# A change to a kernel

A Trainium2 kernel in raw Bass. Each change is traced through the code before it is run; then its result is given, and at the end why.

## The inputs

From the reference program:

~~~python
kernel_name = 'mk_perceiver_d2_seqx_r4_5b85a5'
~~~

The reference program's inputs, by name, type and shape:

~~~text
x: float32 [64, 64, 256]
ctx_1024: float32 [64, 256, 256]
mask_BxS2_ik0: int32 [64, 256]
L0_xattn_Wq: float32 [256, 256]
L0_xattn_bq: float32 [256]
L0_xattn_Wk: float32 [256, 256]
L0_xattn_bk: float32 [256]
L0_xattn_Wv: float32 [256, 256]
L0_xattn_bv: float32 [256]
L0_xattn_Wo: float32 [256, 256]
L0_xattn_bo: float32 [256]
L0_attn_context: float32 [2, 512, 192]
L0_attn_Wq: float32 [256, 1024]
L0_attn_Wk: float32 [192, 1024]
L0_attn_Wv: float32 [192, 1024]
L0_attn_Wout: float32 [1024, 256]
L0_attn_bout: float32 [256]
L0_ffn_ew: float32 [6, 3]
L0_ffn_act_w: float32 [6]
L0_ffn_We: float32 [20, 256, 256]
L0_ffn_be: float32 [20, 256]
L0_ffn_Wq: float32 [6, 256, 256]
L0_ffn_Wk: float32 [6, 256, 256]
L0_ffn_Wv: float32 [6, 256, 256]
L0_ffn_Wo: float32 [6, 256, 256]
L0_ffn_ln_g: float32 [256]
L0_ffn_ln_b: float32 [256]
L1_attn_A: float32 [16]
L1_attn_W_b: float32 [16, 256]
L1_attn_b_b: float32 [16]
L1_attn_W_c: float32 [256, 16]
L1_attn_b_c: float32 [256]
L1_attn_D: float32 [256]
L1_attn_W_t: float32 [1, 256]
L1_attn_b_t: float32 [1]
L1_attn_W_o: float32 [256, 256]
L1_attn_b_o: float32 [256]
L1_ffn_W_fc: float32 [1024, 256]
L1_ffn_b_fc: float32 [1024]
L1_ffn_A_fc: float32 [16, 256]
L1_ffn_B_fc: float32 [1024, 16]
L1_ffn_W_proj: float32 [256, 1024]
L1_ffn_b_proj: float32 [256]
L1_ffn_A_proj: float32 [16, 1024]
L1_ffn_B_proj: float32 [256, 16]
~~~

## The kernel

This version passes the check below. Parts that the changes do not touch are left out, as marked.

~~~python
from contextlib import ExitStack
import concourse.bass as bass
from concourse import mybir
F32 = mybir.dt.float32
I32 = mybir.dt.int32
ALU = mybir.AluOpType
ACT = mybir.ActivationFunctionType
AX = mybir.AxisListType
RMAX = bass.bass_isa.ReduceOp.max
P = 128
B, S, D = 64, 64, 256
TOK = B * S
CTX = 256
DH = D // P
BLK = 512
SUB = BLK // P
NBLK = TOK // BLK
# ... lines 18 to 23 stand in the diff
    for c in range(NODES):
        n_src = min(c + 1, PREV)
# ... lines 26 to 31 left out
class Memory:
    def __init__(self, nc, ctx, stage):
        self.nc, self.ctx, self.stage = nc, ctx, stage
        self.sems = []
    def sb(self, name, shape, dt=F32):
        return self.ctx.enter_context(self.nc.sbuf_tensor(f"{self.stage}_{name}", shape, dt))
    def ps(self, name, shape):
        return self.ctx.enter_context(self.nc.psum_tensor(f"{self.stage}_{name}", shape, F32))
    def sem(self, name):
        self.sems.append(self.nc.alloc_semaphore(f"{self.stage}_{name}"))
        return self.sems[-1]
# ... lines 43 to 61 left out
def keep_clock(pe, ident, bank, count):
    for _ in range(count):
        pe.transpose(bank[:, 0:P], ident[:, :], ident[:, :])
class BlockNorm:
    def __init__(self, mem, const, bank_pair, name="", eps="eps"):
        self.ident, self.mhalf, self.eps = const["ident"], const["mhalf"], const[eps]
        self.stats = mem.sb(name + "stats", [P, SUB, 6])
        self.cell = mem.sb(name + "cell", [P, 1])
        self.mean_var = mem.sb(name + "mean_var", [P, SUB, 2])
        self.var_eps = mem.sb(name + "var_eps", [P, SUB])
        self.rstd = mem.sb(name + "rstd", [P, SUB])
        self.xn = mem.sb(name + "xn", [P, SUB, D]) if bank_pair else None
        self.banks = bank_pair
        self.stats_ready = mem.sem(name + "stats_ready")
        self.var_ready = mem.sem(name + "var_ready")
        self.eps_added = mem.sem(name + "eps_added")
        self.rstd_ready = mem.sem(name + "rstd_ready")
        self.xn_ready = mem.sem(name + "xn_ready")
        self.turned = mem.sem(name + "turned")
        self.turn_copied = mem.sem(name + "turn_copied")
    def vector_stats(self, dve, n, x):
        for s in range(SUB):
            ins = dve.bn_stats(self.stats[:, s, :], x[:, s, :])
        ins.then_inc(self.stats_ready, 1)
        dve.wait_ge(self.stats_ready, n + 1)
        dve.memset(self.cell[:, :], 0.0)
        for s in range(SUB):
            ins = dve.bn_aggr(self.mean_var[:, s, :], self.stats[:, s, :])
        ins.then_inc(self.var_ready, 1)
    def gpsimd_rstd(self, pool, n):
        pool.wait_ge(self.var_ready, n + 1)
        pool.tensor_tensor(self.var_eps[:, :], self.mean_var[:, :, 1], self.eps[:, 0:SUB], ALU.add).then_inc(self.eps_added, 1)
        pool.wait_ge(self.eps_added, n + 1)
        pool.tensor_tensor(self.rstd[:, :], self.var_eps[:, :], self.mhalf[:, 0:SUB], ALU.pow).then_inc(self.rstd_ready, 1)
    def vector_apply(self, dve, n, x, has_last, xn=None):
        xn = self.xn if xn is None else xn
# ... lines 98 to 126 left out
class FfnWeights:
# ... lines 128 to 130 left out
    HI, LO = 0, 1
    NAMES = ("fc", "proj")
    def __init__(self, mem, const, W_fc, b_fc, A_fc, B_fc, W_proj, b_proj, A_proj, B_proj):
        F32R = mybir.dt.float32r
        self.ident = const["ident"]
        self.sources = (W_fc, b_fc, A_fc, B_fc, W_proj, b_proj, A_proj, B_proj)
        F, R = W_fc.shape[0], A_fc.shape[0]
        FT = F // P
        self.F, self.FT = F, FT
        self.x_all = mem.sb("x_all", [P, NBLK * SUB, D])
# ... lines 141 to 145 left out
        self.wT = {"fc": mem.sb("wT_fc", [P, DH, F]), "proj": mem.sb("wT_proj", [P, FT, D])}
# ... lines 147 to 152 left out
        self.scale = mem.sb("scale", [P, 2])
        self.inv_scale = mem.sb("inv_scale", [P, 2])
        self.w_split = {"fc": mem.sb("ws_fc", [P, 2, DH, F], F32R), "proj": mem.sb("ws_proj", [P, 2, FT, D], F32R)}
        self.w_loaded = {name: mem.sem(f"w_loaded_{name}") for name in self.NAMES}
# ... lines 157 to 179 left out
        FT, wq, wT = self.FT, self.wq, self.wT
# ... lines 181 to 191 left out
        wT, lora_a, lora_bT, w_split = self.wT, self.lora_a, self.lora_bT, self.w_split
# ... lines 193 to 300 left out
class WideFront:
    def __init__(self, mem, context, W_q, W_k, W_v, W_out, b_out):
        self.context, self.W_q, self.W_k, self.W_v, self.W_out, self.b_out = context, W_q, W_k, W_v, W_out, b_out
        F16 = mybir.dt.float16
        self.CP, self.CT, self.KEYS = context.shape
        self.CD = self.CP * self.CT
        KEYS = self.KEYS
        self.HEADS, self.DIM = W_q.shape[1] // P, P
        self.KB = KB = KEYS // P
        self.W_LOADS = 4 * 16
        self.x_all = mem.sb("x_all", [P, NBLK * SUB, D])
        self.out_bias = mem.sb("out_bias", [P, D])
        self.w_qo = mem.sb("w_qo", [P, 2, 2 * D])
        self.w_kv = mem.sb("w_kv", [self.CP, 2, 2, self.CT, self.DIM])
        self.parts = mem.sb("parts", [P, 2, 2, KEYS], F16)
        self.probT = mem.sb("probT", [P, 2, 2, 2, 2, KB, P], F16)
        self.c_sb = self.parts[0:self.CP, :, :, :].rearrange("p x a k -> p (x a k)").bitcast(F32).rearrange("p (t k) -> p t k", t=self.CT)
        self.w_v_all = self.probT[0:self.CP, 0, 0].rearrange("p s a k q -> p (s a k q)").bitcast(F32).rearrange("p (t i) -> p t i", t=self.CT)
        self.w_k_all = self.probT[0:self.CP, 0, 1].rearrange("p s a k q -> p (s a k q)").bitcast(F32).rearrange("p (t i) -> p t i", t=self.CT)
# ... lines 320 to 331 stand in the diff
            sp.dma_start(self.w_kv[:, par, at, :, :], w[:, col].rearrange("(t p) i -> p t i", p=self.CP)).then_inc(self.w_loaded[par], 16)
        sp.dma_start(self.w_qo[:, par, 0:D].rearrange("p (t i) -> p t i", i=self.DIM),
                     self.W_q[:, col].rearrange("(t p) i -> p t i", p=P)).then_inc(self.w_loaded[par], 16)
        sp.dma_start(self.w_qo[:, par, D:2 * D], self.W_out[col, :]).then_inc(self.w_loaded[par], 16)
    def load(self, sp):
        sp.dma_start(self.c_sb, self.context).then_inc(self.c_loaded, 16)
# ... lines 338 to 340 left out
        sp.dma_start(self.out_bias[:, :], self.b_out.partition_broadcast(P)).then_inc(self.bias_loaded, 16)
        self.weights(sp, 0, 1)
    def clear_top(self, dve):
        dve.memset(self.top[:, :], 0.0).then_inc(self.top_set, 1)
    def find_top(self, dve, m):
        dve.wait_ge(self.top_set, 1)
        if m == 0:
            dve.wait_ge(self.c_loaded, 16)
        else:
# ... lines 350 to 355 stand in the diff
        self.sources = (ew, act_w, W_pairs, b_columns)
        MAT = W_pairs.shape[2] // 2
# ... lines 358 to 363 left out
        self.w_loaded = mem.sem("w_loaded")
# ... lines 365 to 372 left out
def stage_masked_attention(nc, mem, const, front, common, x_in, ctx_in, mask_in, W_turned, b_columns, b_o):
    HEADS, DIM = 16, 16
    HALF_HEADS = P // DIM
    PAIRS = HEADS // 2
    KT = CTX // P
    UNITS = TOK // P
    STEPS = PAIRS
    PER_BATCH = STEPS // 2
    ROW, ROWS = 4, 2 * DIM
# ... lines 382 to 384 left out
    HI, LO = 0, 1
    PASSES = ((HI, HI), (HI, LO), (LO, HI))
    F32R = mybir.dt.float32r
    ident, mhalf = const["ident"], const["mhalf"]
    x_all = front.x_all
    score = [mem.ps(f"score{i}", [P, 512]) for i in range(ROW)]
# ... lines 391 to 403 stand in the diff
    mean_var = mem.sb("mean_var", [P, 2])
    var_eps = mem.sb("var_eps", [P, 1])
    rstd = mem.sb("rstd", [P, 1])
    xn = mem.sb("xn", [P, D])
    xnT = mem.sb("xnT", [P, DH, P])
    w_kv = mem.sb("w_kv", [P, 2, 2, DH, D], F32R)
# ... lines 410 to 414 left out
    prob = common[:, 0:2 * PAIRS * CTX].rearrange("p (b r c) -> p b r c", b=2, r=PAIRS)
# ... lines 416 to 418 left out
    probT = common[:, 2 * PAIRS * CTX:].rearrange("p (t i k q) -> p t i k q", t=STEPS, i=2, k=KT)
    parity = mem.sb("parity", [P, 2])
    oT = mem.sb("oT", [P, 2, DH, P])
    w_loaded = mem.sem("w_loaded")
# ... lines 423 to 429 left out
    stats_ready = mem.sem("stats_ready")
    var_ready = mem.sem("var_ready")
# ... lines 432 to 434 left out
    xn_ready = mem.sem("xn_ready")
# ... lines 436 to 438 left out
    ctx_split = mem.sem("ctx_split")
# ... lines 440 to 447 left out
    v_copied = mem.sem("v_copied")
# ... lines 449 to 461 left out
    y_ready = mem.sem("y_ready")
    block = mem.block()
    W_LOADS = 3
    Q, K, V, O = range(4)
# ... lines 466 to 505 left out
    def _(pool):
# ... lines 507 to 515 left out
            pool.tensor_tensor(var_eps[:, :], mean_var[:, 1:2], const["eps"][:, 0:1], ALU.add).then_inc(eps_added, 1)
            pool.wait_ge(eps_added, u + 1)
            pool.tensor_tensor(rstd[:, :], var_eps[:, :], mhalf[:, 0:1], ALU.pow).then_inc(rstd_ready, 1)
        def normalise(u, k):
            if positive(u):
                pool.wait_ge(in_turned, u)
            pool.wait_ge(rstd_ready, u + 1)
            pool.tensor_tensor(xn[:, :], x_of(u), mean_var[:, 0:1].to_broadcast([P, D]), ALU.subtract).then_inc(centred, 1)
            pool.wait_ge(centred, u + 1)
            pool.tensor_tensor(xn[:, :], xn[:, :], rstd[:, :].to_broadcast([P, D]), ALU.mult).then_inc(xn_ready, 1)
# ... lines 526 to 539 left out
        def body(u, k, first, last):
# ... lines 541 to 551 left out
            if not last and has_second(u):
                inverse_std(u + 2)
                normalise(u + 2, k)
# ... lines 555 to 560 stand in the diff
        pool.wait_ge(prep_step, 1)
        for part in (HI, LO):
            spread(0, 0, part)
        pool.wait_ge(w_loaded, 16 * W_LOADS)
        inverse_std(1)
        normalise(1, 1)
# ... lines 567 to 570 left out
    def _(pe):
        keep_clock(pe, ident, score[0], 24)
        pe.wait_ge(w_loaded, 16 * W_LOADS)
# ... lines 574 to 655 left out
        def body(u, k, first, last):
# ... lines 657 to 659 left out
                attend_batch(u - 1, 1 - k, 1)
# ... lines 661 to 667 stand in the diff
            turn_probs(u, 3)
# ... lines 669 to 706 left out
    def _(act):
# ... lines 708 to 720 left out
        def copy_q(v_):
# ... lines 722 to 724 left out
            for oh in range(DH):
                ins = act.activation(qT[:, HI, oh].rearrange("p b q -> p (b q)"), ring[1][:, oh * P:(oh + 1) * P], ACT.Identity, bias=bias[:, Q, oh:oh + 1])
# ... lines 727 to 733 left out
        def exp(u, t):
            b, s = t // PER_BATCH, t % PER_BATCH
            act.wait_ge(min_found, u * STEPS + t + 1)
            for i in range(2):
                p = s * 2 + i
                ins = act.activation(prob[:, b, p, :], prob[:, b, p, :], ACT.Exp, bias=row_min[:, b, p:p + 1], scale=-1.0,
# ... lines 740 to 746 left out
        def body(u, k, first, last):
# ... lines 748 to 759 left out
            exp(u, 6)
# ... lines 761 to 767 stand in the diff
                copy_v(u + 1, 1 - k, 0)
            copy_turned(u, 7)
            if not last:
                exp(u + 1, 2)
# ... lines 772 to 777 stand in the diff
        copy_k(0, 0, 0)
# ... lines 779 to 787 left out
    def _(dve):
# ... lines 789 to 824 left out
        def q_lo(v_):
            dve.wait_ge(q_hi, v_ + 1)
            for oh in range(DH):
                lo, hi = (qT[:, part, oh].rearrange("p b q -> p (b q)") for part in (LO, HI))
                ins = low_biased(lo, ring[1][:, oh * P:(oh + 1) * P], bias[:, Q, oh:oh + 1], hi)
# ... lines 830 to 846 left out
        def invert(u, t):
# ... lines 848 to 850 left out
            dve.reciprocal(inv_sum[:, b, two], row_sum[:, b, two]).then_inc(inv_ready, 1)
        def finish(u, k):
            dve.wait_ge(bias_added, u + 1)
            dve.wait_ge(y_mm, u + 2)
            dve.tensor_tensor(x_of(u), ring[0][:, 0:D], x_of(u), ALU.add).then_inc(y_ready, 1)
        def body(u, k, first, last):
            if not last:
                read_mask(u + 1, 1 - k)
            copy_turned(u, 0)
# ... lines 860 to 888 stand in the diff
            if not last:
                find_min(u + 1, 1 - k, 1)
                invert(u + 1, 0)
# ... lines 892 to 899 stand in the diff
        ln_stats(0, 0)
        dve.wait_ge(w_hi, 1)
        merge = "p n h o -> p n (h o)"
        low(w_kv[:, :, LO].rearrange(merge), wT[:, K:V + 1].rearrange(merge), w_kv[:, :, HI].rearrange(merge)).then_inc(w_lo, 1)
        ctx_lo(0, 0)
        read_mask(0, 0)
        dve.wait_ge(w_loaded, 16 * W_LOADS)
        dve.tensor_copy(oT[:, 0], bias[:, V, :].unsqueeze(2).to_broadcast([P, DH, P])).then_inc(prep_step, 1)
# ... lines 908 to 913 stand in the diff
        ln_stats(1, 1)
# ... lines 915 to 921 left out
        pick(UNITS - 1, 1, 1)
        finish(UNITS - 1, 1)
# ... lines 924 to 930 stand in the diff
    FIRST_QUERY, FIRST_SCORES = 2, (4, 5)
    W_LOADS = front.W_LOADS
    KV = 4
    HI, LO = 0, 1
    PASSES = ((HI, HI), (HI, LO), (LO, HI))
# ... lines 936 to 945 stand in the diff
    pv_ps = mem.ps("pv", [P, HALF])
    misc_ps = mem.ps("misc", [P, 512])
    pv_banks = (pv_ps, turn_ps[0][:, 0:HALF])
# ... lines 949 to 961 stand in the diff
    row_max = mem.sb("row_max", [P, 2])
# ... lines 963 to 995 stand in the diff
    bias_added = mem.sem("bias_added")
# ... lines 997 to 1008 left out
    inv_ready = mem.sem("inv_ready")
# ... lines 1010 to 1019 stand in the diff
    y_ready = mem.sem("y_ready")
# ... lines 1021 to 1052 left out
    def xn_of(n):
        return xn_front[:, n] if n < FRONT else xn_ahead
# ... lines 1055 to 1058 left out
    def first_bank(i):
        return score[:, i // 2, i % 2 * 512:(i % 2 + 1) * 512]
    @block.sync
    def _(sp):
# ... lines 1063 to 1084 left out
        def store(n):
            sp.wait_ge(y_added, n * 2 + ((HEADS - 1) * NBLK + 1) * 2)
            sp.dma_start(block_rows(x_out[n * BLK:(n + 1) * BLK, :]), x_all[:, n * SUB:(n + 1) * SUB, :]).then_inc(y_stored, 16)
        for h in range(HEADS):
            for n in range(NBLK):
                unit(h // 2, h % 2, n, n % 2, "close" if n == NBLK - 1 and h + 1 < HEADS else "mid")
        for n in (NBLK - 2, NBLK - 1):
            store(n)
# ... lines 1093 to 1113 stand in the diff
            if s >= 2:
                pool.wait_ge(turned[LO][s - 2], u * 16 + 16)
            elif not isinstance(u, int) or u >= 1:
                pool.wait_ge(turned[LO][s + 2], u * 16)
            pool.tensor_tensor(parts[:, s % 2, LO, :], prob[:, s % 2, :], parts[:, s % 2, HI, :], ALU.subtract).then_inc(part_lo, 1)
        for u in range(NBLK):
# ... lines 1120 to 1126 stand in the diff
                take_rest(u, s)
    @block.tensor
    def _(pe):
        def kv(par, i, bank):
            if i < 2:
                for j, (a, b) in enumerate(PASSES):
                    for c in range(CT):
                        mm = pe.matmul(bank, w_kv_split[:, par, a, 0, c, :], cT[:, b, c, i * 512:(i + 1) * 512],
                                       start=(j == 0 and c == 0), stop=(j == 2 and c == CT - 1))
            else:
                for k in range(KB // 2):
                    kb = (i - 2) * (KB // 2) + k
                    for j, (a, b) in enumerate(PASSES):
                        for c in range(CT):
                            mm = pe.matmul(bank[:, k * DIM:(k + 1) * DIM], cT[:, a, c, kb * P:(kb + 1) * P], w_kv_split[:, par, b, 1, c, :],
                                           start=(j == 0 and c == 0), stop=(j == 2 and c == CT - 1))
            mm.then_inc(kv_ready, 1)
# ... lines 1144 to 1180 left out
        def unit(pair, par, n, u_par, edge):
# ... lines 1182 to 1186 left out
            for s in range(SUB):
# ... lines 1188 to 1214 left out
                if edge in KV_AT and s < 2:
                    i = KV_AT[edge][s]
                    if s == 0:
                        pe.wait_ge(kv_w_lo, h * 2 + 4)
                        pe.wait_ge(y_added, u * 2 - 2)
                    pe.wait_ge(kv_lo, (h + 1) * KV + i)
                    kv(1 - par, i, misc_ps[:, :])
                if edge != "first" and s >= 2:
                    if edge in KV_AT and s == 2:
# ... lines 1224 to 1246 stand in the diff
        pe.wait_ge(kv_lo, KV)
        pe.wait_ge(q_lo, 1)
# ... lines 1249 to 1253 left out
        for hf in range(2):
            half = UNITS * 2 - 2 + hf
            pe.wait_ge(y_added, half)
            project_out(half, hf, 1)
    @block.scalar
    def _(act):
# ... lines 1260 to 1268 stand in the diff
        def query_hi(u, u_par):
# ... lines 1270 to 1282 stand in the diff
        def output_hi(half, hf):
            act.wait_ge(pv_ready, half + 3)
            act.activation(oT[:, hf, HI, :], pv_banks[hf][:, :], ACT.Copy, scale=v_up).then_inc(o_hi, 1)
# ... lines 1286 to 1301 left out
        def unit(pair, par, n, u_par, edge):
            h, u = head_and_unit(pair, par, n)
            g = u * SUB
            ahead = block_ahead(pair, par, n)
            for s in range(SUB):
# ... lines 1307 to 1320 left out
                if s == 0 and ahead is not None:
                    normalise(ahead)
                if edge != "first" and s == 1:
                    output_hi(u * 2 - 2, 0)
                if edge in KV_AT and s < 2:
                    i = KV_AT[edge][s]
# ... lines 1327 to 1349 stand in the diff
        take_leading(0, 0)
        walk(act, unit)
        for hf in range(2):
            output_hi(UNITS * 2 - 2 + hf, hf)
    @block.vector
    def _(dve):
        def low(dst, src, hi):
            return dve.tensor_tensor(dst, src, hi.bitcast(F32), ALU.subtract)
        def weights_lo(count, par):
            dve.wait_ge(w_hi, count)
# ... lines 1360 to 1370 stand in the diff
        def query_lo(u, u_par):
            dve.wait_ge(q_hi, u + 1)
            dve.scalar_tensor_tensor(qT[:, u_par, LO, :], query_ps[:, :], Q_DOWN, qT[:, u_par, HI, :], ALU.mult, ALU.subtract).then_inc(q_lo, 1)
# ... lines 1374 to 1377 left out
        def add_output(half, hf, n, u_par):
            dve.wait_ge(y_ready, half + 1)
            for s in range(hf * 2, hf * 2 + 2):
                x = x_all[:, rows(n * SUB + s, 1), :].rearrange("p s d -> p (s d)")
                ins = dve.scalar_tensor_tensor(x, misc_ps[:, s % 2 * D:(s % 2 + 1) * D], inv_sum[:, u_par, s:s + 1], x, ALU.mult, ALU.add)
            ins.then_inc(y_added, 1)
# ... lines 1384 to 1392 left out
        def unit(pair, par, n, u_par, edge):
# ... lines 1394 to 1396 left out
            ahead = block_ahead(pair, par, n)
            for s in range(SUB):
# ... lines 1399 to 1407 left out
                if s >= 2 and ahead is not None:
                    turned_lo(ahead, s - 2, query_ps)
                if s == 0 and edge != "last":
                    query_lo(u + 1, 1 - u_par)
# ... lines 1412 to 1423 stand in the diff
                    add_output(u * 2 - 1, 1, block_before, 1 - u_par)
# ... lines 1425 to 1427 left out
        def turned_lo(n, t, bank):
# ... lines 1429 to 1482 stand in the diff
        walk(dve, unit)
        for hf in range(2):
            output_lo(UNITS * 2 - 2 + hf, hf)
            add_output(UNITS * 2 - 2 + hf, hf, NBLK - 1, 1)
def stage_cell(nc, mem, const, front, x_in, W_own, ln_g, ln_b, x_out):
    HEADS = 8
    DIM = D // HEADS
    ROW = HEADS // DH
# ... lines 1491 to 1493 left out
    ident = const["ident"]
# ... lines 1495 to 1497 left out
    HI, LO = 0, 1
    PASSES = ((HI, HI), (HI, LO), (LO, HI))
    F32R = mybir.dt.float32r
    MAT = DH * D
    EDGE_AT, OUT_AT, FUSED_AT, SET = 0, MAT, 2 * MAT, 5 * MAT
    score = [mem.ps(f"score{i}", [P, 512]) for i in range(ROW)]
    ring = [mem.ps(f"ring{i}", [P, 512]) for i in range(2)]
# ... lines 1505 to 1519 left out
    xn = mem.sb("xn", [P, 2, SUB, D])
# ... lines 1521 to 1523 left out
    prob = front.common[:, 0:2 * ROW * BLK].rearrange("p (x r t) -> p x r t", x=2, r=ROW)
    probT = front.common[:, 2 * ROW * BLK:3 * ROW * BLK].rearrange("p (r t) -> p r t", r=ROW)
# ... lines 1526 to 1532 left out
    w_loaded, raw_loaded = front.w_loaded, front.raw_loaded
# ... lines 1534 to 1565 left out
    y_ready = mem.sem("y_ready")
    y_stored = [mem.sem(f"y_stored{i}") for i in range(2)]
    block = mem.block()
    W_LOADS = 3
    PAIRS = 3 * NODES
# ... lines 1571 to 1586 left out
    EARLY = ROW // 2
    RING_SLOT, RING_LAST, RING_END, RING_AHEAD = 6, 8, 6, 2 * DH + EARLY
    LATE_AT, EARLY_AT, Q_AT = 0, ROW - EARLY, ROW
# ... lines 1590 to 1645 left out
        for X in range(2):
# ... lines 1647 to 1684 left out
        def turn_input(blk, X, banks=score):
# ... lines 1686 to 1699 left out
        def project_k(c, X, halves=range(DH)):
# ... lines 1701 to 1868 left out
        def copy_input(proj, X, banks=score):
# ... lines 1870 to 1872 left out
        def copy_k(proj, c, halves=range(DH)):
# ... lines 1874 to 1980 left out
        for X in range(2):
# ... lines 1982 to 1984 left out
        def normalise(blk, X, turned):
            dve.wait_ge(x_loaded, (blk + 1) * 16)
            norm.vector_stats(dve, blk, x_ln)
            if turned is not None:
                dve.wait_ge(proj_ready, turned)
            norm.vector_apply(dve, blk, x_ln, False, xn[:, X])
        def low(dst, src, hi, bias=None):
# ... lines 1992 to 2025 left out
        def input_rest(blk, X, banks=score):
# ... lines 2027 to 2111 left out
def stage_context_attention(nc, mem, const, x_in, ctx_even, ctx_odd, x_out):
    PAIR = 2 * S
    UNITS = TOK // PAIR
    NBUF = 8
    KT = CTX // P
    ident, mhalf = const["ident"], const["mhalf"]
    x_sb = mem.sb("x", [P, NBUF, D])
    HALF = 2 * KT * D
    ctx_both = mem.sb("ctx", [P, NBUF // 2, 3 * HALF])
    stats = mem.sb("stats", [P, 2, 6])
    cell = mem.sb("cell", [P, 1])
    mean_var = mem.sb("mean_var", [P, NBUF, 2])
    var_eps = mem.sb("var_eps", [P, 2, 1])
    rstd = mem.sb("rstd", [P, NBUF, 1])
    xn = mem.sb("xn", [P, 2, D])
# ... lines 2127 to 2129 left out
    neg_max = mem.sb("neg_max", [P, 2])
    prob = mem.sb("prob", [P, 2, CTX])
    row_sum = mem.sb("row_sum", [P, 2])
    inv_sum = mem.sb("inv_sum", [P, 2])
    probT = mem.sb("probT", [P, 2, KT, P])
# ... lines 2135 to 2141 left out
    var_ready = mem.sem("var_ready")
    stats_ready = mem.sem("stats_ready")
    eps_added = mem.sem("eps_added")
    rstd_ready = mem.sem("rstd_ready")
    xn_ready = mem.sem("xn_ready")
# ... lines 2147 to 2157 left out
    y_ready = mem.sem("y_ready")
# ... lines 2159 to 2172 left out
        at = 0 if even(k) else HALF
# ... lines 2174 to 2204 left out
            pool.tensor_tensor(var_eps[:, k % 2, :], mean_var[:, k, 1:2], const["eps"][:, 0:1], ALU.add).then_inc(eps_added, 1)
# ... lines 2206 to 2367 left out
def stage_scan(nc, mem, const, ffn, x_in, A, W_b, b_b, W_c, b_c, D_skip, W_t, b_t, W_o, b_o):
# ... lines 2369 to 2371 left out
    EARLY = 4
    HI, LO = 0, 1
# ... lines 2374 to 2376 left out
    ident = const["ident"]
    bank = [mem.ps(f"bank{i}", [P, 512]) for i in range(8)]
# ... lines 2379 to 2396 left out
    x_all = ffn.x_all
# ... lines 2398 to 2404 left out
    w_loaded = mem.sem("w_loaded")
# ... lines 2406 to 2421 left out
    y_ready = mem.sem("y_ready")
# ... lines 2423 to 2588 left out
        def stats_of(n):
            if isinstance(n, int) and n < EARLY:
                dve.wait_ge(x_loaded[n], 16)
            else:
                dve.wait_ge(rest_loaded, 16)
            norm.vector_stats(dve, n, of_block(n))
# ... lines 2595 to 2653 left out
def stage_ffn(nc, mem, const, ffn, x_out):
    F, FT = ffn.F, ffn.FT
    HI, LO = 0, 1
    PASSES = ((HI, HI), (HI, LO), (LO, HI))
    F32R = mybir.dt.float32r
    bank = [mem.ps(f"bank{i}", [P, 512]) for i in range(8)]
    turn_banks, fc_banks, out_banks = bank[0:2], bank[2:6], bank[6:8]
    norm = BlockNorm(mem, const, turn_banks)
    x_all, w_split, fc_bias = ffn.x_all, ffn.w_split, ffn.fc_bias
# ... lines 2663 to 2671 left out
    y_ready = mem.sem("y_ready")
# ... lines 2673 to 2749 left out
        def normalise(n):
            norm.vector_stats(dve, n, of_block(n))
            norm.vector_apply(dve, n, of_block(n), not isinstance(n, int) or n > 0)
# ... lines 2753 to 2788 left out
        mem = Memory(nc, outer, "const")
        const = {"ident": mem.sb("ident", [P, P])} | {n: mem.sb(n, [P, 8]) for n in ("mhalf", "eps", "eps_cell")}
# ... lines 2791 to 2822 left out
    ctx = a.pop("ctx_1024").reshape(B // 2, 2, CTX // P, P, D).transpose(0, 3, 1, 2, 4).reshape(B // 2, P, -1)
# ... lines 2824 to 2852 left out
~~~

## The check

Each version is built for the chip and then run in the instruction-level simulator with its race detector on. The run must end, and the outputs must be finite and agree with the reference within bounds. A version can fail by a data race, a semaphore race, a deadlock, NaN or inf, wrong values, a read of memory that it has not written, or a refusal by the build. The simulator fills memory that was never written with NaN and refuses most reads of bytes that still belong to an earlier tile.

## Change 1, to the kernel above

~~~diff
--- before.py
+++ after.py
@@ -18,6 +18,7 @@
 LN_EPS = 1e-5
 CELL_EPS = 1e-6
 NODES, PREV = 6, 5
+WIDE_SHARP = 1.5
 def cell_edges():
     edge, source = [], []
     first_edge = 0
@@ -320,12 +321,47 @@
         self.w_q_all = self.probT[:, 1, 1].rearrange("p s a k q -> p (s a k q)").bitcast(F32).rearrange("p (t i) -> p t i", t=DH)
         self.top_row = self.probT[0:4, 1, 0].rearrange("p s a k q -> p (s a k q)").bitcast(F32)[:, 0:P]
         self.top = mem.sb("top", [P, 4])
+        self.cT_home = mem.sb("cT", [P, 2, self.CT, KEYS], F16)
+        self.prob = mem.sb("prob", [P, 2, KEYS])
+        self.w_split_home = mem.sb("w_split", [P, 4 * KEYS], F16)
+        self.cT = self.cT_home[0:self.CP]
+        halves = 8 * self.CT * self.DIM
+        self.w_kv_split = self.w_split_home[0:self.CP, 0:halves].rearrange("p (x a w t i) -> p x a w t i", x=2, a=2, w=2, t=self.CT)
+        self.w_q_split = self.w_split_home[:, halves:halves + 4 * D].rearrange("p (x a i) -> p x a i", x=2, a=2)
+        self.xn_front = self.prob[:, :, :].rearrange("p x (s d) -> p x s d", d=D)
+        self.stats = mem.sb("stats", [P, NBLK * SUB, 6])
+        self.mean_var = mem.sb("mean_var", [P, NBLK * SUB, 2])
+        self.var_eps = mem.sb("var_eps", [P, NBLK * SUB])
+        self.neg_mean = mem.sb("neg_mean", [P, NBLK * SUB])
+        self.rstd = mem.sb("rstd", [P, NBLK * SUB])
+        self.shift = mem.sb("shift", [P, NBLK * SUB])
+        self.all_top = mem.sb("all_top", [4, 1])
+        self.up = mem.sb("up", [P, 4])
+        self.down = mem.sb("down", [P, 4])
+        self.qk_up = mem.sb("qk_up", [P, 2])
+        self.s_up = mem.sb("s_up", [P, 2])
+        self.v_up = mem.sb("v_up", [P, 1])
         self.c_loaded = mem.sem("c_loaded")
         self.bias_loaded = mem.sem("bias_loaded")
         self.w_loaded = [mem.sem(f"w_loaded{i}") for i in range(2)]
         self.all_loaded = mem.sem("all_loaded")
         self.top_set = mem.sem("top_set")
         self.top_found = mem.sem("top_found")
+        self.top_turned = mem.sem("top_turned")
+        self.top_spread = mem.sem("top_spread")
+        self.top_shared = mem.sem("top_shared")
+        self.scale_step = mem.sem("scale_step")
+        self.c_hi = mem.sem("c_hi")
+        self.c_lo = mem.sem("c_lo")
+        self.kv_w_hi = mem.sem("kv_w_hi")
+        self.kv_w_lo = mem.sem("kv_w_lo")
+        self.stats_ready = mem.sem("stats_ready")
+        self.var_ready = mem.sem("var_ready")
+        self.var_step = mem.sem("var_step")
+        self.shift_ready = mem.sem("shift_ready")
+        self.xn_ready = mem.sem("xn_ready")
+    C_AT, V_AT, K_AT, Q_AT = (slice(m, m + 1) for m in range(4))
+    TOP = 2.0 ** 14
     def weights(self, sp, pair, par):
         col = rows((pair * 2 + par) * self.DIM, self.DIM)
         for at, w in ((0, self.W_k), (1, self.W_v)):
@@ -350,6 +386,71 @@
             dve.wait_ge(self.all_loaded, 48)
         of = (self.c_sb, self.w_v_all, self.w_k_all, self.w_q_all)[m]
         dve.tensor_reduce(self.top[0:of.shape[0], m:m + 1], of, AX.XY, ALU.max, apply_absolute_value=True).then_inc(self.top_found, 1)
+    def tensor_turn_top(self, pe, bank, ident):
+        pe.wait_ge(self.top_found, 4)
+        pe.transpose(bank[0:4, 0:P], self.top[:, :], ident[:, :]).then_inc(self.top_turned, 1)
+    def vector_spread_top(self, dve, bank):
+        dve.wait_ge(self.top_turned, 1)
+        dve.tensor_reduce(self.all_top[:, :], bank[0:4, 0:P], AX.X, ALU.max).then_inc(self.top_spread, 1)
+        dve.wait_ge(self.top_spread, 1)
+        dve.tensor_scalar(self.top_row[:, :], self.all_top[:, :].to_broadcast([4, P]), 1.0, None, ALU.mult).then_inc(self.top_spread, 1)
+    def tensor_share_top(self, pe, bank, ident):
+        pe.wait_ge(self.top_spread, 2)
+        pe.transpose(bank[:, P:P + 4], self.top_row[:, :], ident[0:4, 0:4]).then_inc(self.top_shared, 1)
+    def vector_scales(self, dve, bank):
+        dve.wait_ge(self.top_shared, 1)
+        dve.tensor_scalar(self.up[:, :], bank[:, P:P + 4], 1.0 / self.TOP, 1e-34, ALU.mult, ALU.max).then_inc(self.scale_step, 1)
+        dve.wait_ge(self.scale_step, 1)
+        dve.reciprocal(self.down[:, :], self.up[:, :]).then_inc(self.scale_step, 1)
+    def vector_rescales(self, dve, sharp):
+        up = self.up
+        dve.wait_ge(self.scale_step, 2)
+        dve.tensor_scalar(self.v_up[:, :], up[:, self.V_AT], up[:, self.C_AT], self.CD * self.TOP, ALU.mult, ALU.mult).then_inc(self.scale_step, 1)
+        dve.tensor_scalar(self.qk_up[:, 0:1], up[:, self.K_AT], up[:, self.C_AT], self.CD * self.TOP, ALU.mult, ALU.mult).then_inc(self.scale_step, 1)
+        dve.wait_ge(self.scale_step, 4)
+        dve.tensor_scalar(self.s_up[:, 0:1], self.qk_up[:, 0:1], up[:, self.Q_AT], sharp * D, ALU.mult, ALU.mult).then_inc(self.scale_step, 1)
+        dve.wait_ge(self.scale_step, 5)
+        dve.tensor_scalar(self.s_up[:, 1:2], self.s_up[:, 0:1], -1.0, None, ALU.mult).then_inc(self.scale_step, 1)
+    def scalar_context_hi(self, act):
+        act.wait_ge(self.c_loaded, 16)
+        act.wait_ge(self.scale_step, 2)
+        for c in range(self.CT):
+            act.activation(self.cT[:, 0, c, :], self.c_sb[:, c, :], ACT.Copy, scale=self.down[0:self.CP, self.C_AT]).then_inc(self.c_hi, 1)
+    def vector_context_lo(self, dve, c):
+        dve.wait_ge(self.c_hi, c + 1)
+        dve.scalar_tensor_tensor(self.cT[:, 1, c, :], self.c_sb[:, c, :], self.down[0:self.CP, self.C_AT], self.cT[:, 0, c, :],
+                                 ALU.mult, ALU.subtract).then_inc(self.c_lo, 1)
+    def scalar_kv_weights_hi(self, act, par):
+        for at, of in ((0, self.K_AT), (1, self.V_AT)):
+            act.activation(self.w_kv_split[:, par, 0, at], self.w_kv[:, par, at], ACT.Copy, scale=self.down[0:self.CP, of]).then_inc(self.kv_w_hi, 1)
+    def vector_kv_weights_lo(self, dve, count, par):
+        dve.wait_ge(self.kv_w_hi, count)
+        for at, of in ((0, self.K_AT), (1, self.V_AT)):
+            dve.scalar_tensor_tensor(self.w_kv_split[:, par, 1, at], self.w_kv[:, par, at], self.down[0:self.CP, of],
+                                     self.w_kv_split[:, par, 0, at], ALU.mult, ALU.subtract).then_inc(self.kv_w_lo, 1)
+    def vector_stats(self, dve, n):
+        for s in range(n * SUB, (n + 1) * SUB):
+            ins = dve.bn_stats(self.stats[:, s, :], self.x_all[:, s, :])
+        ins.then_inc(self.stats_ready, 1)
+        dve.wait_ge(self.stats_ready, n + 1)
+        for s in range(n * SUB, (n + 1) * SUB):
+            ins = dve.bn_aggr(self.mean_var[:, s, :], self.stats[:, s, :])
+        ins.then_inc(self.var_ready, 1)
+    def gpsimd_rstd(self, pool, n, const):
+        at = slice(n * SUB, (n + 1) * SUB)
+        pool.wait_ge(self.var_ready, n + 1)
+        pool.tensor_scalar(self.neg_mean[:, at], self.mean_var[:, at, 0], -1.0, None, ALU.mult).then_inc(self.var_step, 1)
+        pool.tensor_tensor(self.var_eps[:, at], self.mean_var[:, at, 1], const["eps"][:, 0:SUB], ALU.add).then_inc(self.var_step, 1)
+        pool.wait_ge(self.var_step, n * 3 + 2)
+        pool.tensor_tensor(self.rstd[:, at], self.var_eps[:, at], const["mhalf"][:, 0:SUB], ALU.pow).then_inc(self.var_step, 1)
+        pool.wait_ge(self.var_step, n * 3 + 3)
+        pool.tensor_tensor(self.shift[:, at], self.neg_mean[:, at], self.rstd[:, at], ALU.mult).then_inc(self.shift_ready, 1)
+    def scalar_normalise(self, act, n, xn):
+        act.wait_ge(self.shift_ready, n + 1)
+        for s in range(SUB):
+            at = n * SUB + s
+            ins = act.activation(xn[:, s, :], self.x_all[:, at, :], ACT.Identity, bias=self.shift[:, at:at + 1], scale=self.rstd[:, at:at + 1])
+        ins.then_inc(self.xn_ready, 1)
 class CellFront:
     RAW = 8
     def __init__(self, mem, ew, act_w, W_pairs, b_columns):
@@ -391,13 +492,14 @@
     turn = mem.ps("turn", [P, 512])
     heads = mem.ps("heads", [P, 512])
     ring = [mem.ps(f"ring{i}", [P, 512]) for i in range(2)]
-    wT = mem.sb("wT", [P, 4, DH, D])
+    spare = heads[:, 2 * P:4 * P]
+    wT = front.w_split_home[:, :].bitcast(F32).rearrange("p (n h o) -> p n h o", n=4, h=DH)
     bias = mem.sb("bias", [P, 3, DH])
     out_bias = mem.sb("out_bias", [P, D])
     head_mask = mem.sb("head_mask", [P, HALF_HEADS])
-    ctx_sb = mem.sb("ctx", [P, 2, DH, 2 * CTX])
-    mask_sb = mem.sb("mask", [P, 2, 2 * CTX], I32)
-    shut = mem.sb("shut", [P, 2, 2, CTX])
+    ctx_sb = front.cT_home[:, :, :, :].rearrange("p a t k -> p (a t k)").bitcast(F32).rearrange("p (k h c) -> p k h c", k=2, h=DH)
+    mask_sb = front.prob[:, 0, :].bitcast(I32).rearrange("p (k c) -> p k c", k=2)
+    shut = front.prob[:, 1, :].rearrange("p (k b c) -> p k b c", k=2, b=2)
     stats = mem.sb("stats", [P, 6])
     cell = mem.sb("cell", [P, 1])
     score_cell = mem.sb("score_cell", [P, 1])
@@ -555,6 +657,8 @@
             if not last:
                 scale_probs(u + 1, 0)
             add_bias(u, k)
+            if last:
+                front.gpsimd_rstd(pool, 0, const)
         pool.wait_ge(pool_set, 3)
         inverse_std(0)
         normalise(0, 0)
@@ -661,7 +765,11 @@
             if not last:
                 project_q(nxt)
             turn_probs(u, 1)
+            if last:
+                front.tensor_turn_top(pe, spare, ident)
             scores(u, k, 1)
+            if last:
+                front.tensor_share_top(pe, spare, ident)
             turn_probs(u, 2)
             if not last:
                 project_k(nxt, 0)
@@ -761,7 +869,13 @@
             if not last:
                 copy_k(u + 1, 1 - k, 1)
             exp(u, 7)
+            if last:
+                act.wait_ge(ctx_split, UNITS)
+                front.scalar_context_hi(act)
             copy_turned(u, 5)
+            if last:
+                act.wait_ge(front.w_loaded[0], front.W_LOADS)
+                front.scalar_kv_weights_hi(act, 0)
             if not last:
                 exp(u + 1, 0)
                 exp(u + 1, 1)
@@ -772,6 +886,8 @@
                 if has_second(u):
                     copy_x(u + 2)
                 copy_v(u + 1, 1 - k, 1)
+            else:
+                front.scalar_normalise(act, 0, front.xn_front[:, 0])
         split_ctx(0, 0)
         copy_x(0)
         copy_q(0)
@@ -860,29 +976,40 @@
             invert(u, 2)
             if not first:
                 pick(u - 1, 1 - k, 1)
-            if not last:
+            if last:
+                front.vector_spread_top(dve, spare)
+            else:
                 ctx_lo(u + 1, 1 - k)
             invert(u, 3)
             find_min(u, k, 4)
             if not last:
                 q_lo(u + 1)
             find_min(u, k, 5)
+            if last:
+                front.vector_scales(dve, spare)
             invert(u, 4)
             if not last and has_second(u):
                 ln_stats(u + 2, k)
             find_min(u, k, 6)
             find_min(u, k, 7)
             invert(u, 5)
-            if not last:
+            if last:
+                front.vector_rescales(dve, WIDE_SHARP * front.DIM ** -0.5)
+            else:
                 k_lo(u + 1, 1 - k, 0)
             copy_turned(u, 4)
             invert(u, 6)
             if not last:
                 k_lo(u + 1, 1 - k, 1)
             invert(u, 7)
+            if last:
+                dve.wait_ge(y_ready, SUB)
+                front.vector_stats(dve, 0)
             pick(u, k, 0)
             if not first:
                 finish(u - 1, 1 - k)
+            if last:
+                front.vector_context_lo(dve, 0)
             if not last:
                 find_min(u + 1, 1 - k, 0)
             copy_turned(u, 6)
@@ -892,8 +1019,11 @@
                 find_min(u + 1, 1 - k, 2)
                 find_min(u + 1, 1 - k, 3)
                 invert(u + 1, 1)
-            if isinstance(u, int):
-                front.find_top(dve, u if u <= 1 else u - UNITS + 4)
+            else:
+                front.vector_context_lo(dve, 1)
+                front.vector_kv_weights_lo(dve, 2, 0)
+            if isinstance(u, int) and not last:
+                front.find_top(dve, u + 1 if u <= 1 else 3)
         front.clear_top(dve)
         dve.wait_ge(pool_set, 3)
         dve.tensor_reduce(parity[:, :], head_mask[:, :].rearrange("p (r o) -> p o r", o=2), AX.X, ALU.add).then_inc(prep_step, 1)
@@ -908,6 +1038,7 @@
         q_lo(0)
         dve.wait_ge(y_mm, 1)
         dve.tensor_tensor(out_bias[:, :], heads[:, 0:D], out_bias[:, :], ALU.add).then_inc(prep_step, 1)
+        front.find_top(dve, 0)
         for oh in range(DH):
             k_lo(0, 0, oh)
         dve.wait_ge(w_loaded, 16 * W_LOADS)
@@ -924,7 +1055,6 @@
 def stage_wide_attention(nc, mem, const, front, cell_front, x_out):
     CD, KEYS, HEADS, DIM = front.CD, front.KEYS, front.HEADS, front.DIM
     KB, CP, CT = front.KB, front.CP, front.CT
-    SHARP = 1.5 * DIM ** -0.5
     HALF = BLK // 2
     UNITS = HEADS * NBLK
     FRONT = 2
@@ -936,10 +1066,9 @@
     F32R = mybir.dt.float32r
     F16 = mybir.dt.float16
     LIFT = 15 * 0.6931471805599453
-    TOP = 2.0 ** 14
     XN = 2.0 ** 10
     Q_DOWN = 1.0 / (XN * D)
-    KV_DOWN = 1.0 / (CD * TOP)
+    KV_DOWN = 1.0 / (CD * front.TOP)
     ident = const["ident"]
     score = mem.ps("score", [P, 2, KEYS])
     turn_ps = [mem.ps(f"turn{i}", [P, 512]) for i in range(2)]
@@ -949,13 +1078,12 @@
     query_ps = turn_ps[1]
     KV_AT = {"keys": {0: 0, 1: 1}, "close": {0: 2, 1: 3}}
     x_all, w_qo, w_kv, out_bias = front.x_all, front.w_qo, front.w_kv, front.out_bias
-    parts, probT, c_sb, top, top_row = front.parts, front.probT, front.c_sb, front.top, front.top_row
-    c_loaded, bias_loaded, w_loaded, top_found = front.c_loaded, front.bias_loaded, front.w_loaded, front.top_found
+    parts, probT, cT, prob = front.parts, front.probT, front.cT, front.prob
+    w_q_split, w_kv_split = front.w_q_split, front.w_kv_split
+    bias_loaded, w_loaded = front.bias_loaded, front.w_loaded
+    c_lo, kv_w_lo, xn_ready, scale_step = front.c_lo, front.kv_w_lo, front.xn_ready, front.scale_step
     xnT = mem.sb("xnT", [P, 2, DH, TOK], F16)
-    cT = mem.sb("cT", [CP, 2, CT, KEYS], F16)
-    w_q_split = mem.sb("w_q_split", [P, 2, 2, D], F16)
     w_o_split = mem.sb("w_o_split", [P, 2, 2, D], F32R)
-    w_kv_split = mem.sb("w_kv_split", [CP, 2, 2, 2, CT, DIM], F16)
     kT = mem.sb("kT", [P, 2, 2, KEYS], F16)
     v = mem.sb("v", [P, 2, 2, KB, DIM], F16)
     qT = mem.sb("qT", [P, 2, 2, BLK], F16)
@@ -963,33 +1091,11 @@
     neg_max = mem.sb("neg_max", [P, 2])
     row_sum = mem.sb("row_sum", [P, 2, SUB])
     inv_sum = mem.sb("inv_sum", [P, 2, SUB])
-    prob = mem.sb("prob", [P, 2, KEYS])
-    all_top = mem.sb("all_top", [4, 1])
-    up = mem.sb("up", [P, 4])
-    down = mem.sb("down", [P, 4])
-    qk_up = mem.sb("qk_up", [P, 2])
-    s_up = mem.sb("s_up", [P, 2])
-    v_up_col = mem.sb("v_up", [P, 1])
-    C_AT, V_AT, K_AT, Q_AT = (slice(m, m + 1) for m in range(4))
-    v_up = v_up_col[:, :]
+    down, s_up, v_up = front.down, front.s_up, front.v_up[:, :]
+    Q_AT = front.Q_AT
     oT = mem.sb("oT", [P, 2, 2, HALF], F32R)
-    xn_front = prob[:, :, :].rearrange("p x (s d) -> p x s d", d=D)
+    xn_front = front.xn_front
     xn_ahead = v[:, 1].rearrange("p a k d -> p (a k d)").bitcast(F32).rearrange("p (s d) -> p s d", d=D)
-    stats = mem.sb("stats", [P, NBLK * SUB, 6])
-    mean_var = mem.sb("mean_var", [P, NBLK * SUB, 2])
-    var_eps = mem.sb("var_eps", [P, NBLK * SUB])
-    neg_mean = mem.sb("neg_mean", [P, NBLK * SUB])
-    rstd = mem.sb("rstd", [P, NBLK * SUB])
-    shift = mem.sb("shift", [P, NBLK * SUB])
-    c_hi = mem.sem("c_hi")
-    c_lo = mem.sem("c_lo")
-    kv_w_hi = mem.sem("kv_w_hi")
-    kv_w_lo = mem.sem("kv_w_lo")
-    stats_ready = mem.sem("stats_ready")
-    var_ready = mem.sem("var_ready")
-    var_step = mem.sem("var_step")
-    shift_ready = mem.sem("shift_ready")
-    xn_ready = mem.sem("xn_ready")
     xn_turned = mem.sem("xn_turned")
     xn_hi = mem.sem("xn_hi")
     xn_lo = mem.sem("xn_lo")
@@ -1010,10 +1116,6 @@
     part_hi = mem.sem("part_hi")
     part_lo = mem.sem("part_lo")
     turned = [[mem.sem(f"turned{part}{s}") for s in range(SUB)] for part in range(2)]
-    top_turned = mem.sem("top_turned")
-    top_spread = mem.sem("top_spread")
-    top_shared = mem.sem("top_shared")
-    scale_step = mem.sem("scale_step")
     pv_ready = mem.sem("pv_ready")
     o_hi = mem.sem("o_hi")
     o_lo = mem.sem("o_lo")
@@ -1093,21 +1195,12 @@
         sp.wait_ge(y_stored, 16 * NBLK)
     @block.gpsimd
     def _(pool):
-        def rstd_of(n):
-            at = slice(n * SUB, (n + 1) * SUB)
-            pool.wait_ge(var_ready, n + 1)
-            pool.tensor_scalar(neg_mean[:, at], mean_var[:, at, 0], -1.0, None, ALU.mult).then_inc(var_step, 1)
-            pool.tensor_tensor(var_eps[:, at], mean_var[:, at, 1], const["eps"][:, 0:SUB], ALU.add).then_inc(var_step, 1)
-            pool.wait_ge(var_step, n * 3 + 2)
-            pool.tensor_tensor(rstd[:, at], var_eps[:, at], const["mhalf"][:, 0:SUB], ALU.pow).then_inc(var_step, 1)
-            pool.wait_ge(var_step, n * 3 + 3)
-            pool.tensor_tensor(shift[:, at], neg_mean[:, at], rstd[:, at], ALU.mult).then_inc(shift_ready, 1)
         def add_bias(n):
             pool.wait_ge(xn_ready, n + 1)
             x = x_all[:, n * SUB:(n + 1) * SUB, :]
             pool.tensor_tensor(x, x, out_bias[:, :].unsqueeze(1).to_broadcast([P, SUB, D]), ALU.add).then_inc(bias_added, 1)
-        for n in range(FRONT + 1):
-            rstd_of(n)
+        for n in range(1, FRONT + 1):
+            front.gpsimd_rstd(pool, n, const)
         pool.wait_ge(bias_loaded, 16)
         def take_rest(u, s):
             pool.wait_ge(part_hi, u * SUB + s + 1)
@@ -1120,7 +1213,7 @@
             for s in range(SUB):
                 take_rest(u, s)
             if u + FRONT + 1 < NBLK:
-                rstd_of(u + FRONT + 1)
+                front.gpsimd_rstd(pool, u + FRONT + 1, const)
             add_bias(u)
         with pool.Fori(NBLK, UNITS) as u:
             for s in range(SUB):
@@ -1224,23 +1317,18 @@
                         pe.wait_ge(kv_lo, (h + 1) * KV + KV_AT[edge][1] + 1)
                     pe.wait_ge(y_added, u * 2 - 4 + s)
                     project_out(u * 2 - 4 + s, s - 2, before)
-        pe.wait_ge(top_found, 4)
-        pe.transpose(misc_ps[0:4, 0:P], top[:, :], ident[:, :]).then_inc(top_turned, 1)
-        keep_clock(pe, ident, pv_ps, 24)
-        pe.wait_ge(top_spread, 2)
-        pe.transpose(misc_ps[:, P:P + 4], top_row[:, :], ident[0:4, 0:4]).then_inc(top_shared, 1)
         pe.wait_ge(xn_ready, 1)
         for t in range(DH):
             turn_half(0, t, turn_ps[t])
-        keep_clock(pe, ident, pv_ps, 8)
         pe.wait_ge(c_lo, CT)
         pe.wait_ge(kv_w_lo, 2)
-        for i in range(KV):
+        for i in range(KV - 1):
             kv(0, i, first_bank(i))
         pe.wait_ge(xn_ready, 2)
         for t in range(DH):
             pe.wait_ge(xn_lo, t + 1)
             turn_half(1, t, turn_ps[t])
+        kv(0, KV - 1, first_bank(KV - 1))
         pe.wait_ge(xn_lo, FRONT * DH)
         pe.wait_ge(w_lo, 2)
         query(0, 0)
@@ -1260,9 +1348,6 @@
         def weights_hi(head, par):
             act.activation(w_q_split[:, par, HI, :], w_qo[:, par, 0:D], ACT.Copy, scale=down[:, Q_AT]).then_inc(w_hi, 1)
             act.activation(w_o_split[:, par, HI, :], w_qo[:, par, D:2 * D], ACT.Copy).then_inc(w_hi, 1)
-        def kv_weights_hi(par):
-            for at, of in ((0, K_AT), (1, V_AT)):
-                act.activation(w_kv_split[:, par, HI, at], w_kv[:, par, at], ACT.Copy, scale=down[0:CP, of]).then_inc(kv_w_hi, 1)
         def kv_hi_part(par, i, bank, count):
             act.wait_ge(kv_ready, count)
             act.activation(kv_dst(par, i, HI), bank, ACT.Copy, scale=KV_DOWN).then_inc(kv_hi, 1)
@@ -1270,13 +1355,9 @@
             act.wait_ge(q_ready, u + 1)
             act.activation(qT[:, u_par, HI, :], query_ps[:, :], ACT.Copy, scale=Q_DOWN).then_inc(q_hi, 1)
         def normalise(n):
-            act.wait_ge(shift_ready, n + 1)
             if n > FRONT:
                 act.wait_ge(xn_turned, n * DH)
-            for s in range(SUB):
-                at = n * SUB + s
-                ins = act.activation(xn_of(n)[:, s, :], x_all[:, at, :], ACT.Identity, bias=shift[:, at:at + 1], scale=rstd[:, at:at + 1])
-            ins.then_inc(xn_ready, 1)
+            front.scalar_normalise(act, n, xn_of(n))
         def turned_hi(n, t, bank):
             act.wait_ge(xn_turned, n * DH + t + 1)
             act.activation(xnT[:, HI, t, n * BLK:(n + 1) * BLK], bank[:, :], ACT.Copy, scale=XN).then_inc(xn_hi, 1)
@@ -1327,23 +1408,19 @@
                     kv_hi_part(1 - par, i, misc_ps[:, :], (h + 1) * KV + i + 1)
                 if edge == "split" and s == 1:
                     act.wait_ge(w_loaded[1 - par], (pair + par + 1) * W_LOADS)
-                    kv_weights_hi(1 - par)
+                    front.scalar_kv_weights_hi(act, 1 - par)
                 if edge == "keys" and s == 2:
                     weights_hi(h + 1, 1 - par)
-        normalise(0)
-        act.wait_ge(scale_step, 2)
-        for c in range(CT):
-            act.activation(cT[:, HI, c, :], c_sb[:, c, :], ACT.Copy, scale=down[0:CP, C_AT]).then_inc(c_hi, 1)
-        act.wait_ge(w_loaded[0], W_LOADS)
-        kv_weights_hi(0)
         for t in range(DH):
             turned_hi(0, t, turn_ps[t])
+        weights_hi(0, 0)
+        kv_hi_part(0, 0, first_bank(0), 1)
         normalise(1)
-        weights_hi(0, 0)
-        for i in range(KV):
+        for i in range(1, KV - 1):
             kv_hi_part(0, i, first_bank(i), i + 1)
         for t in range(DH):
             turned_hi(1, t, turn_ps[t])
+        kv_hi_part(0, KV - 1, first_bank(KV - 1), KV)
         act.wait_ge(scale_step, 6)
         query_hi(0, 0)
         exp(0, 0, 0)
@@ -1360,11 +1437,6 @@
             dve.scalar_tensor_tensor(w_q_split[:, par, LO, :], w_qo[:, par, 0:D], down[:, Q_AT], w_q_split[:, par, HI, :],
                                      ALU.mult, ALU.subtract).then_inc(w_lo, 1)
             low(w_o_split[:, par, LO, :], w_qo[:, par, D:2 * D], w_o_split[:, par, HI, :]).then_inc(w_lo, 1)
-        def kv_weights_lo(count, par):
-            dve.wait_ge(kv_w_hi, count)
-            for at, of in ((0, K_AT), (1, V_AT)):
-                dve.scalar_tensor_tensor(w_kv_split[:, par, LO, at], w_kv[:, par, at], down[0:CP, of], w_kv_split[:, par, HI, at],
-                                         ALU.mult, ALU.subtract).then_inc(kv_w_lo, 1)
         def kv_lo_part(par, i, bank, count):
             dve.wait_ge(kv_hi, count)
             dve.scalar_tensor_tensor(kv_dst(par, i, LO), bank, KV_DOWN, kv_dst(par, i, HI), ALU.mult, ALU.subtract).then_inc(kv_lo, 1)
@@ -1412,12 +1484,12 @@
                 if edge != "first" and s == 1:
                     output_lo(u * 2 - 2, 0)
                 if s == 1 and ahead is not None and ahead + 1 < NBLK:
-                    stats_of(ahead + 1)
+                    front.vector_stats(dve, ahead + 1)
                 if edge in KV_AT and s < 2:
                     i = KV_AT[edge][s]
                     kv_lo_part(1 - par, i, misc_ps[:, :], (h + 1) * KV + i + 1)
                 if edge == "split" and s == 1:
-                    kv_weights_lo(h * 2 + 4, 1 - par)
+                    front.vector_kv_weights_lo(dve, h * 2 + 4, 1 - par)
                 if edge == "keys" and s == 2:
                     weights_lo(h * 2 + 4, 1 - par)
                 if edge != "first" and s == 3:
@@ -1429,54 +1501,18 @@
             dve.wait_ge(xn_hi, n * DH + t + 1)
             block = slice(n * BLK, (n + 1) * BLK)
             dve.scalar_tensor_tensor(xnT[:, LO, t, block], bank[:, :], XN, xnT[:, HI, t, block], ALU.mult, ALU.subtract).then_inc(xn_lo, 1)
-        def stats_of(n):
-            for s in range(n * SUB, (n + 1) * SUB):
-                ins = dve.bn_stats(stats[:, s, :], x_all[:, s, :])
-            ins.then_inc(stats_ready, 1)
-            dve.wait_ge(stats_ready, n + 1)
-            for s in range(n * SUB, (n + 1) * SUB):
-                ins = dve.bn_aggr(mean_var[:, s, :], stats[:, s, :])
-            ins.then_inc(var_ready, 1)
-        def spread_top():
-            dve.wait_ge(top_turned, 1)
-            dve.tensor_reduce(all_top[:, :], misc_ps[0:4, 0:P], AX.X, ALU.max).then_inc(top_spread, 1)
-            dve.wait_ge(top_spread, 1)
-            dve.tensor_scalar(top_row[:, :], all_top[:, :].to_broadcast([4, P]), 1.0, None, ALU.mult).then_inc(top_spread, 1)
-        def find_scales():
-            dve.wait_ge(top_shared, 1)
-            dve.tensor_scalar(up[:, :], misc_ps[:, P:P + 4], 1.0 / TOP, 1e-34, ALU.mult, ALU.max).then_inc(scale_step, 1)
-            dve.wait_ge(scale_step, 1)
-            dve.reciprocal(down[:, :], up[:, :]).then_inc(scale_step, 1)
-            dve.wait_ge(scale_step, 2)
-        def find_rescales():
-            dve.tensor_scalar(v_up, up[:, V_AT], up[:, C_AT], CD * TOP, ALU.mult, ALU.mult).then_inc(scale_step, 1)
-            dve.tensor_scalar(qk_up[:, 0:1], up[:, K_AT], up[:, C_AT], CD * TOP, ALU.mult, ALU.mult).then_inc(scale_step, 1)
-            dve.wait_ge(scale_step, 4)
-            dve.tensor_scalar(s_up[:, 0:1], qk_up[:, 0:1], up[:, Q_AT], SHARP * D, ALU.mult, ALU.mult).then_inc(scale_step, 1)
-            dve.wait_ge(scale_step, 5)
-            dve.tensor_scalar(s_up[:, 1:2], s_up[:, 0:1], -1.0, None, ALU.mult).then_inc(scale_step, 1)
-            dve.wait_ge(scale_step, 6)
-        def context_lo(c):
-            dve.wait_ge(c_hi, c + 1)
-            dve.scalar_tensor_tensor(cT[:, LO, c, :], c_sb[:, c, :], down[0:CP, C_AT], cT[:, HI, c, :], ALU.mult, ALU.subtract).then_inc(c_lo, 1)
-        dve.memset(qk_up[:, :], 0.0).then_inc(pv_ready, 2)
-        stats_of(0)
-        spread_top()
-        stats_of(1)
-        find_scales()
-        for c in range(CT):
-            context_lo(c)
-        kv_weights_lo(2, 0)
+        dve.memset(neg_max[:, :], 0.0).then_inc(pv_ready, 2)
+        front.vector_stats(dve, 1)
         for t in range(DH):
             turned_lo(0, t, turn_ps[t])
-        find_rescales()
         weights_lo(2, 0)
-        for i in range(KV):
+        for i in range(KV - 1):
             kv_lo_part(0, i, first_bank(i), i + 1)
         for t in range(DH):
             turned_lo(1, t, turn_ps[t])
-        stats_of(FRONT)
+        kv_lo_part(0, KV - 1, first_bank(KV - 1), KV)
         query_lo(0, 0)
+        front.vector_stats(dve, FRONT)
         for s in range(2):
             find_max(s, s)
         invert_sum(0, 0, 0)
~~~

### Trace

1. Hunks in order.
- `WIDE_SHARP` replaces the local `SHARP`.
- `WideFront` gains `cT_home`, `prob`, `w_split_home`, the norm and scale columns, their semaphores, and methods for scales, hi/lo splits and block norms.
- In masked attention, `wT`, `ctx_sb`, `mask_sb` and `shut` become views of those buffers. `spare` is `heads` columns 256 to 511.
- Pool's last body adds `gpsimd_rstd(0)`. PE adds two transposes into `spare`. Act adds context hi, kv weights hi and normalise 0. DVE adds spread, scales, rescales, stats 0, context lo and weights lo, and `find_top` moves earlier.
- Wide attention drops the same work from its prologue, moves `kv(0, 3)` after the turns of block 1, and memsets `neg_max` instead of `qk_up`.

2. Do the views fit? `prob[:, 0, :]` must hold 2*512 int32, so KEYS is 1024. This also matches `xn_front` with 4*256. `shut` needs 2*2*256 = 1024 fp32 and fits `prob[:, 1, :]`. `ctx_sb` needs 2*2*512 = 2048 fp32 = 8192 bytes; `cT_home` has 2*CT*1024*2 bytes, equal for CT = 2. `w_split_home` is 4096 halves = 2048 fp32 = 4*2*256, the old `wT`. `halves` = 8*2*128 = 2048, plus 4*D = 1024, gives 3072 of 4096. In the masked stage three 8 KiB buffers replace equal amounts, so growth is only small columns. The wide stage grows by about 2 KiB. The stage totals cannot be formed from the printed lines.

3. Which live `wT` bytes are overwritten? In halves, Q is 0..1023, K 1024..2047, V 2048..3071, O 3072..4095. `scalar_kv_weights_hi(act, 0)` writes x=0, a=0: 0..511; the lo part writes 512..1023. Both lie in Q. O, which the last output projection still needs, is untouched. The last use of Q is the projection for unit 31, issued in body 30 by `project_q(nxt)`. Act's `copy_q(31)` reads its result in `ring[1]` before act reaches the new writes, and DVE's lo write follows `kv_w_hi`. K and V are split into `w_kv` in the prologue. No live Q read remains on this reading; the bodies of the projections are left out.

4. Is `ctx_sb` still read when `cT` is written? Act waits for `ctx_split` at UNITS, then `scale_step` at 2. DVE raises `scale_step` in body 31, after its `ctx_lo(31)` in body 30, and `ctx_lo(31)`, which raises `ctx_split`, waits for the `ctx_hi` of act's own split of context 31. Both readers precede the overwrite. `cT` lo is written by DVE after `c_hi`.

5. Does `xn_front[:, 0]` overwrite a mask being read? `read_mask(31)` is in DVE body 30. Stats 0 in body 31 raise `var_ready`, pool raises `shift_ready`, and act's normalise waits for it. That chain orders the write. `xn_front[:, 1]`, over `shut`, is written only in the wide stage.

6. Are block 0's x values final? Units 0 to 3 are its four subs. DVE waits `y_ready` at SUB = 4, and each `finish` raises it by 1 after the last add. At u = 31 this is long met. The out bias of wide attention is added later, after `xn_ready`. The values agree with the old place.

7. `find_top` counts: prologue 0, body 0 gives 1, body 1 gives 2, body 30 gives 3. The old formula shows that 30 and 31 are the integer trips at the end. `top_found` reaches 4 before body 31. `find_top(0)` now waits for `c_loaded` in the prologue; the place of `load` in the sync queue is left out.

8. Deadlock in body 31? PE turns step 1, turns the top, issues scores 1, then waits `top_spread` 2. DVE issues copy 0, invert 2, pick(30, 1), then the spread, which waits `top_turned`. Turning step 1 needs no DVE work beyond copy 0 and earlier inverts. DVE then does `find_min` 4 and 5 and waits `top_shared`; PE reaches that with scores 1 and the spread done. Act does context hi after `exp(u, 7)`, whose `find_min` 7 follows the scales. Act's weights hi follows copy 5; DVE's copy 4 comes before it, and DVE waits for `kv_w_hi` only at the body's end. Pool waits `var_ready` after its bias add, and DVE's stats wait for nothing later. Act's normalise is last. No cycle appears.

9. Do the transposes into `spare` disturb `heads`? Bytes are disjoint if the heads occupy columns 0 to 255, as `heads[:, 0:D]` and the name suggest. Per the Trainium skill's page on PSUM, a transpose of fp32 with its first flag clears the bank's written bits on its quadrants. PE issues in order, and the transposes stand outside `attend_batch`, so no group there should be open. The other side is collision: `tensor_turn_top` waits only for `top_found`, while DVE `pick(30, ..., 1)` may be reading `heads`. Turning step 1 is tied at most to copy 0, which precedes that pick. Likewise `vector_scales` may read `spare` while PE begins a later attend. The same page says different engines in one bank and quadrant collide even at disjoint columns. No printed wait orders these; waits inside `turn_probs`, `attend_batch` and `scores` are left out. This stays open: it is possible on a schedule, not certain.

10. Scale steps: up 1, down 2, `v_up` 3, `qk_up` 4, wait 4, `s_up` 5, wait 5, negated 6. The next stage waits 6 in act. Same factors: `sharp * D` with 1.5 * DIM ** -0.5. `top_row` is written by DVE before the second transpose, guarded by `top_spread` 2. DVE may read PSUM, and `w_kv` is complete at `w_loaded[0]` = 64.

11. Norm counts across stages: `var_step` is 3 after block 0; block 1 waits 5 and 6, block 2 waits 8 and 9. Pool starts at n = 1, DVE at stats 1, then FRONT. `xn_ready` is 1 at entry and 2 after normalise(1). The semaphores persist, with no second block 0.

12. Wide prologue order. PE: turns 0, kv 0 to 2, turns 1, kv 3. Act: turned hi 0, weights, kv hi 0, normalise 1, kv hi 1 and 2, turned hi 1, kv hi 3. DVE: stats 1, turned lo 0, weights lo, kv lo 0 to 2, turned lo 1, kv lo 3, query lo, stats 2. Each wait has its source earlier in another queue: of the kv counts, PE's `xn_ready` 2 needs kv_ready 1 only. Stats 2 come before the first unit; pool's wait for them holds nothing that query 0 needs. `neg_max` is first written by the memset and later by `find_max` on the same in-order engine.

13. Weighing: aliases, counts and queue orders close. The riskiest new access is the PE transpose into the `heads` bank beside DVE's pick, which the printed lines separate by columns only; its bank ordering is not shown. The riskiest alias, kv weights over Q, closes by `copy_q(31)` preceding it on act. The forecast is a pass, with the bank conflict as the leading alternative.

Verdict before the run: it passes the check (chance of passing: 64 in 100).

### Result

The version failed with a data race.

~~~text
PsumBankConflict: PSUM bank conflict (core 0): PE WRITE(mask_heads) and the earlier DVE READ(mask_heads) both use PSUM bank 5, partitions 0-31, and nothing orders them: the earlier instruction is DVE instruction #1866 and engine PE is only synchronized with DVE instructions through #1864.
Prior Instruction I-2771 : DVE TensorScalarPtr wait:S[mask_heads_ready]>=124 out=[dt.float32@mask_oT_set+64:[[512, 128], [128, 2], [1, 64]]] in=[dt.float32@mask_heads_set:[[512, 128], [128, 2], [1, 64]], dt.float32@mask_parity_set:[[2, 128], [1, 1]]] op0=AluOpType.mult reverse0=False op1=AluOpType.bypass reverse1=False apply_transpose=False is_tensor_scalar_addr=False is_scalar_tensor_tensor=False is_tensor_tensor_scan=False negate_second_output=False  update:S[mask_o_picked]++1
Current Instruction I-1651 :  PE Matmult wait:S[front_top_found]>=4 out=[dt.float32@mask_heads_set+256:[[512, 4], [1, 128]]] in=[dt.float32@const_ident_set:[[128, 128], [1, 128]], dt.float32@front_top_set:[[4, 128], [1, 4]]] start_tensor_calc=True stop_tensor_calc=True is_transpose=True tile_size=(128, 32) tile_position=(0, 0)  update:S[front_top_turned]++1
~~~

## Trying a fix

Step 9 found this: PE I-1651, waiting only for `front_top_found` 4, writes PSUM bank 5 while DVE I-2771, instruction #1866 of `pick(30, ..., 1)`, may read it. PE knows DVE through #1864. `find_top(3)` must follow that pick; the later `vector_scales` read needs a PE wait too.

~~~diff
--- before.py
+++ after.py
@@ -775,4 +775,6 @@
                 project_k(nxt, 0)
             turn_probs(u, 3)
+            if last:
+                pe.wait_ge(front.scale_step, 1)
             if not last:
                 project_k(nxt, 1)
@@ -978,4 +980,5 @@
                 pick(u - 1, 1 - k, 1)
             if last:
+                front.find_top(dve, 3)
                 front.vector_spread_top(dve, spare)
             else:
@@ -1023,6 +1026,6 @@
                 front.vector_context_lo(dve, 1)
                 front.vector_kv_weights_lo(dve, 2, 0)
-            if isinstance(u, int) and not last:
-                front.find_top(dve, u + 1 if u <= 1 else 3)
+            if isinstance(u, int) and u <= 1:
+                front.find_top(dve, u + 1)
         front.clear_top(dve)
         dve.wait_ge(pool_set, 3)
~~~

The fourth `top_found` increment now comes from a DVE instruction behind the pick, so PE's existing wait orders the first transpose. `scale_step` 1 orders the next heads write after the `spare` read, if that write follows `turn_probs(u, 3)`, as is likely. DVE reaches both increments with PE work already issued, so a deadlock is unlikely. A conflict in left-out lines or another fault hidden so far is the main risk. Chance of passing: 80 in 100.

The patched version passed the check.

The run confirms that the patched version passes; it was not run on a chip. The patch cures the reported fault: `find_top(3)` now follows the pick in DVE's queue. It gives up finding the fourth maximum in body 30. The cause says the `vector_scales` read "needs a PE wait too"; that guesses at left-out lines. No run tested the `scale_step` wait alone, so it is unproven and may be more order than needed.

## Why change 1 failed

The Trainium skill's PSUM page goes by bank and 32-partition quadrant: two different engines must be kept apart there, disjoint columns included. Before the change, the top transposes wrote `misc_ps` in the wide stage's prologue, so they stood in a later stage than the picks.

A chip would be harmed whenever the two accesses overlap: that page measured a TensorE write against a VectorE read, at disjoint columns too, as an error with mostly wrong read data.

The trace in hindsight. Step 9 named the pair and the bank rule, then left it "possible on a schedule, not certain", and step 13 forecast a pass on that basis. The check rejects an unordered pair on any schedule, so an unclosed pair should have outweighed everything that closed.

The printed code pointed the same way. `tensor_turn_top` has one wait, and its count was met in body 30. The body of `turn_probs` is left out, but `turn_probs(u, 1)` very likely needs no more of DVE than `copy_turned(u, 0)`, and that copy stands before the pick in body 31.

Step 9's second worry, `vector_scales` reading `spare` beside a later attend in `heads`, was not reported. The patched version keeps `spare` in that bank and adds a PE wait on `scale_step`; whether left-out waits already ordered the two is not shown.

Step 12 closed the two writers of `neg_max` by "in-order engine". The conclusion stands: the patched version keeps both writers, and the block statistics, other DVE instructions and several waits lie between them. The reason given was thin, because the Trainium skill's page on the Vector engine measured stale reads between two consecutive instructions of that engine with no semaphore, so queue order alone is not a fence.

To carry over. When a PE write is put into unused columns of a PSUM bank that another engine reads or writes in the same 32-partition quadrant, look for an order between the write and each of that engine's accesses there, the earlier and the later ones. The order may come through a chain of waits. Disjoint columns do not help, and a pair left without such an order should decide the forecast.
